# A change to a kernel

A Trainium2 kernel in raw Bass. Each change is traced through the code before it is run; then its result is given, and at the end why.

## The inputs

From the reference program:

~~~python
kernel_name = 'mk_cond_resid_d1_seqx_r4_ac04f9'
~~~

The reference program's inputs, by name, type and shape:

~~~text
x: float32 [32, 64, 1024]
cond_512: float32 [32, 128]
L0_cond_weights: float32 [4, 64, 64, 3]
L0_cond_biases: float32 [4, 64]
L0_cond_mod_w: float32 [4, 64, 128]
L0_cond_mod_b: float32 [4, 64]
~~~

## The kernel

This version passes the check below. Parts that the changes do not touch are left out, as marked.

~~~python
from contextlib import ExitStack
import concourse.bass as bass
from concourse import mybir
F32 = mybir.dt.float32
ACT = mybir.ActivationFunctionType
ALU = mybir.AluOpType
AX_X = mybir.AxisListType.X
P = 128
BLUR = (1, 3, 3, 1)
BLURS = (1, 6, 15, 20, 15, 6, 1)
V_A0, V_B0, V_E1, V_E2, V_D3, V_SB1, V_SB2, NVEC = range(8)
W_S0, W_D3, W_C, W_E2, W_A0, NPV = range(6)
def modulated_conv_kernel(nc, x, cond, weights, biases, mod_w, mod_b, out):
    B, C, L = x.shape
    LAYERS, _, _, K = weights.shape
    STYLE = cond.shape[1]
    PAIRS = B // 2
    SCALE2 = 1.0 / (C * K * K)
    SCALE = float(SCALE2 ** 0.5)
    EPS = 1e-8
    BP = B + 2
    NR, NF, NH = 3, 5, 7
    EDGE = 3
    XW = L + 6
    NO, NE = 259, 260
    NM, NQ = 256, 128
    BASE = 508
    LATE = 4
    NX, NO_T, NW = 5, 7, 3
    ctx = ExitStack()
    with ctx:
        def sb(name, shape, dt=F32):
            return ctx.enter_context(nc.sbuf_tensor(name, shape, dt))
        def ps(name, shape):
            return ctx.enter_context(nc.psum_tensor(name, shape, F32))
        def sem(name):
            return ctx.enter_context(nc.semaphore(name))
        def bufs(make, name, n, *a):
            return [make(f"{name}{s}", *a) for s in range(n)]
        ident = sb("ident", [P, P])
        wn = sb("wn", [C, LAYERS, C, K])
# ... lines 42 to 44 left out
        biases2 = sb("biases2", [P, 2, LAYERS])
        mbias, bias = biases2[:, 0], biases2[:, 1]
        mwT = sb("mwT", [P, LAYERS, C])
        cT = sb("cT", [P, B])
        style = sb("style", [P, LAYERS, B])
        style2 = sb("style2", [C, LAYERS, B])
        wsq = sb("wsq", [C, LAYERS, C, K])
# ... lines 52 to 57 left out
        dm = sb("dm", [P, LAYERS, B])
        vec = sb("vec", [P, NVEC, BP])
        pvec = sb("pvec", [P, NPV, PAIRS])
        cid2 = sb("cid2", [C, 12, C])
# ... lines 62 to 73 left out
        o_st = sb("o_st", [P, 3, C])
        xe = sb("xe", [C, 2, B, 8])
        xse = sb("xse", [C, 2, B, 8])
        x0e = sb("x0e", [P, 2, B, 7])
        ye = sb("ye", [P, 2, B, 6])
        ze = sb("ze", [P, 2, B, 5])
        yc = sb("yc", [P, B])
        zc = sb("zc", [P, B])
        oe = sb("oe", [C, B, 2, EDGE])
        oep = sb("oep", [P, PAIRS, 2, EDGE])
        xin = bufs(sb, "xin", NX, [P, XW])
        w0s = bufs(sb, "w0s", 2, [P, K, C])
# ... lines 86 to 109 left out
        x_loaded = bufs(sem, "x_loaded", NX)
        put = {n: sem(f"put_{n}") for n in ("styleT", "bias", "w0T", "w2T", "wsumT", "style", "demod",
                                            "GT", "FT", "oT", "x0e", "ye", "ze", "oe", "yc", "zc", "oc")}
        coef_made = sem("coef_made")
        blur_step = sem("blur_step")
        copied = {n: sem(f"copied_{n}") for n in ("styleT", "wsumT", "w0T", "G_mv", "V_st", "F_st", "w2T", "o_st")}
        made = {n: sem(f"made_{n}") for n in ("cid", "bias", "wsum", "style2", "dt", "s0", "e2", "e1", "a0", "vec", "y_st", "z_st",
                                              "zc", "xse", "x0e", "ye", "ze", "yc", "c", "oe", "oep", "F_dup", "e_read")}
        dve_step = sem("dve_step")
        act_step = sem("act_step")
# ... lines 120 to 124 left out
        ud_made = sem("ud_made")
        uu_made = sem("uu_made")
        A_made = sem("A_made")
        R_done = sem("R_done")
        R_evac = sem("R_evac")
        H_done = sem("H_done")
        H_evac = sem("H_evac")
        H_added = sem("H_added")
        H_sums1 = sem("H_sums1")
        H_sums = sem("H_sums")
        H_placed = sem("H_placed")
        H_crossed = sem("H_crossed")
        m2_done = sem("m2_done")
        m1_done = sem("m1_done")
        mid_done = sem("mid_done")
        m13_done = sem("m13_done")
        t_made = sem("t_made")
        s_made = sem("s_made")
        e_made = sem("e_made")
        z_made = sem("z_made")
        out_made = sem("out_made")
        z_scaled = sem("z_scaled")
        x_added = sem("x_added")
        edge_put = sem("edge_put")
        stored = bufs(sem, "stored", NO_T)
        def wait(eng, s, value):
            if value > 0:
                eng.wait_ge(s, value)
        def sum_blocks(eng, p):
            eng.wait_ge(H_added, p + 1)
            w = Hw[p % NW]
            eng.tensor_tensor(w[:, 0, 9:6:-1], w[:, 0, 2:7:2], w[:, 0, 1:6:2], ALU.add).then_inc(H_sums1, 1)
            eng.tensor_tensor(w[:, 0, 12:14], w[:, 0, 6:1:-4], w[:, 0, 4::-4], ALU.add).then_inc(H_sums, 1)
            eng.wait_ge(H_sums1, p + 1)
            eng.tensor_tensor(w[:, 0, 10], w[:, 0, 7], w[:, 0, 8], ALU.add).then_inc(H_sums, 1)
            eng.tensor_tensor(w[:, 0, 11], w[:, 0, 9], w[:, 0, 0], ALU.add).then_inc(H_sums, 1)
        def col(v, n):
            return vec[:, v, n:n + 1]
        def pcol(v, p):
            return pvec[:, v, p:p + 1]
        block = ctx.enter_context(nc.Block())
        @block.gpsimd
        def _(pool):
            pool.memset(ident[:], 0.0).then_inc(zeroed, 1)
            pool.wait_ge(zeroed, 1)
            pool.affine_select(out=ident[:], in_=ident[:], compare_op=ALU.not_equal, fill=1.0, base=0,
                               pattern=[[-1, P]], channel_multiplier=1).then_inc(ident_made, 1)
            for t in (z_st, xe, x0e, ye, ze, y_st):
                pool.memset(t[:], 0.0).then_inc(zeroed, 1)
            for j, v in enumerate(BLUR):
# ... lines 175 to 177 left out
            V = wn[:, 2].rearrange("o i k -> o k i")
# ... lines 179 to 182 left out
            pool.wait_ge(w_loaded, 16)
            pool.wait_ge(zeroed, 7)
            pool.wait_ge(coef_made, len(BLUR))
            n = len(BLUR)
            for k in range(K):
                pool.tensor_tensor(prod[:, k], wn[:, 1, :, k].unsqueeze(1).to_broadcast([C, n, C]),
                                   coef[:].to_broadcast([C, n, C]), ALU.mult).then_inc(blur_step, 1)
            for k in range(K):
                pool.wait_ge(blur_step, K + k)
                pool.tensor_tensor(y_st[0:C, k:k + n], y_st[0:C, k:k + n], prod[:, k], ALU.add).then_inc(blur_step, 1)
            pool.wait_ge(blur_step, 2 * K)
            pool.tensor_copy(y_st[C:P, 4:6], y_st[0:C, 2:4]).then_inc(made["y_st"], 1)
            pool.wait_ge(copied["F_st"], 1)
            pool.tensor_copy(F_st[C:P, NF:], F_st[0:C, 0:3]).then_inc(made["F_dup"], 1)
            pool.wait_ge(copied["w2T"], 1)
            for dst, k in ((z_st[C:P, 0, 0:C], 0), (z_st[0:C, 1, 0:C], 1), (z_st[0:C, 1, C:P], 0),
                           (z_st[C:P, 1, 0:C], 2), (z_st[C:P, 1, C:P], 1), (z_st[0:C, 2, C:P], 2)):
                pool.tensor_copy(dst, w2T[:, k]).then_inc(made["z_st"], 1)
            pool.wait_ge(made["s0"], 1)
            pool.wait_ge(e_loaded, 32)
            for side in range(2):
                pool.tensor_tensor(xse[:, side], xe[:, side],
                                   style[0:C, 0, :].unsqueeze(2).to_broadcast([C, B, 8]), ALU.mult)\
                    .then_inc(made["xse"], 1)
            def put_edges(p):
                pool.wait_ge(made["oep"], 2)
                wait(pool, stored[p % NO_T], 32 * (p // NO_T))
                ends = ot[p % NO_T][:]
                ends = bass.AP(ends.tensor, ends.offset, [list(ends.ap[0]), [L - EDGE, 2], [1, EDGE]])
                pool.tensor_copy(ends, oep[:, p]).then_inc(edge_put, 1)
            def place_H(p):
                w = Hw[p % NW]
                pool.wait_ge(H_sums, 3 * (p + 1))
                pool.tensor_copy(w[C:P, 1], w[0:C, 0]).then_inc(H_placed, 1)
                pool.wait_ge(H_placed, 2 * p - 1)
                pool.tensor_copy(w[0:C, 1], w[C:P, 0]).then_inc(H_placed, 1)
                pool.wait_ge(H_placed, 2 * p)
            for p in range(-1, PAIRS):
                if p == LATE - 1:
                    for q in range(LATE):
                        put_edges(q)
                if p >= LATE:
                    put_edges(p)
                if p + 2 < PAIRS:
                    sum_blocks(pool, p + 2)
                    place_H(p + 2)
            p = PAIRS - 2
            n = (L - 2 * EDGE) // 2
            pool.wait_ge(stored[p % NO_T], 32 * (p // NO_T))
            i0 = EDGE + n
            pool.wait_ge(z_scaled, 1)
            pool.tensor_tensor(ot[p % NO_T][:, i0:i0 + n], z_sb[p % 2][:, 1, 1:1 + n], xin[p % NX][:, i0 + 1:i0 + 1 + n],
                               ALU.add).then_inc(x_added, 1)
        @block.sync
        def _(sp):
            sp.dma_start(mwn[:], mod_w.rearrange("(t l) c s -> (l c) t s", t=2)).then_inc(mw_loaded, 16)
            sp.dma_start(wn[:], weights.rearrange("l o i k -> o l i k")).then_inc(w_loaded, 16)
            def load(p, h):
                of = slice(h * L // 2, (h + 1) * L // 2)
                wait(sp, le_done, p - NX + 1)
                wait(sp, out_made, p - NX + 1)
                sp.dma_start(xin[p % NX][:, 1 + of.start:1 + of.stop],
                             x[2 * p:2 * p + 2, :, of].rearrange("a c l -> (a c) l")).then_inc(x_loaded[p % NX], 16)
            def store(p, h):
                of = slice(h * L // 2, (h + 1) * L // 2)
                if p < PAIRS - 2:
                    sp.wait_ge(out_made, p + 1)
                elif p == PAIRS - 2 and h:
                    sp.wait_ge(x_added, 1)
                else:
                    sp.wait_ge(out_made, p + 1 + h)
                sp.wait_ge(edge_put, p + 1)
                sp.dma_start(out[2 * p:2 * p + 2, :, of].rearrange("a c l -> (a c) l"), ot[p % NO_T][:, of])\
                    .then_inc(stored[p % NO_T], 16)
# ... lines 257 to 260 left out
            sp.wait_ge(zeroed, 3)
            sp.dma_start(xe[:, 0, :, 1:8], x[:, :, 0:7].rearrange("b c n -> c b n")).then_inc(e_loaded, 16)
            sp.dma_start(xe[:, 1, :, 0:7], x[:, :, L - 7:L].rearrange("b c n -> c b n")).then_inc(e_loaded, 16)
            between = (1, 4, 7)
            others = [p for p in range(PAIRS) if p not in between]
# ... lines 266 to 286 left out
        def _(pe):
            def taps_transposed(l, bank, c0):
                for k in range(K):
                    ins = pe.matmul(bank[0:C, c0 + k * C:c0 + (k + 1) * C], wn[:, l, :, k], ident[0:C, 0:C],
                                    start=True, stop=True)
                return ins
            def blurred_taps(l, bank, cid, n):
                for k in range(K):
                    for h in range(2):
                        b0 = 2 + h - k
                        ins = pe.matmul(bank[h * C:(h + 1) * C, 0:n * C], wn[:, l, :, k],
                                        cid[:, b0:b0 + 2 * n - 1:2, :], start=(k == 0), stop=(k == K - 1),
                                        skip_group_check=True)
                return ins
            b_m13 = [p_m13[:, h].rearrange("p a n -> p (a n)") for h in range(2)]
            pe.wait_ge(warm_made, 1)
# ... lines 303 to 312 left out
            for h in range(2):
                ins = pe.matmul(p_le[h * C:(h + 1) * C, 1, 0:2 * LAYERS], bn[:], ident[0:2 * LAYERS, 0:2 * LAYERS],
                                start=True, stop=True)
            ins.then_inc(put["bias"], 1)
            pe.wait_ge(copied["styleT"], 1)
            for l in range(LAYERS):
                ins = pe.matmul(p_m2[0:C, 1, l * B:(l + 1) * B], mwT[:, l], cT[:], start=True, stop=True)
            ins.then_inc(put["style"], 1)
            pe.wait_ge(w_loaded, 16)
            taps_transposed(0, b_m13[0], 0).then_inc(put["w0T"], 1)
# ... lines 323 to 335 left out
            ins.then_inc(put["demod"], 1)
            def layer0(p, bank, n, first, done):
                for k in range(K):
                    for s in range(2):
                        rows = slice(s * C, (s + 1) * C)
                        for h in range(2):
                            i0 = h * BASE + first + k
                            ins = pe.matmul(bank[h * C:(h + 1) * C, s, 0:n], w0s[p % 2][rows, k, :],
                                            xin[p % NX][rows, i0:i0 + 2 * n - 1:2], start=(k == 0),
                                            stop=(k == K - 1), skip_group_check=True)
                ins.then_inc(done, 1)
            def layer0_odd(p):
                pe.wait_ge(w0s_made, p + 1)
                pe.wait_ge(x_loaded[p % NX], 32 * (p // NX + 1))
                wait(pe, uo_made, p)
                if p > 0:
                    pe.wait_ge(R_evac, 2 * (p + 1))
                wait(pe, e_made, p - 1)
                layer0(p, p_lo, NO, 1, lo_done)
            def layer0_even(p):
                wait(pe, ud_made, p)
                wait(pe, H_evac, min(p + 1, PAIRS))
                wait(pe, H_added, min(p + 1, PAIRS))
                layer0(p, p_le, NE, 0, le_done)
            def compose_R(p):
# ... lines 361 to 363 left out
                for b, (even, odd) in enumerate((((slice(0, 3, 2), 0, 2), (slice(1, 2), 0, 1)),
                                                 ((slice(1, 2), 1, 1), (slice(0, 3, 2), 0, 2)),
                                                 ((slice(0, 3, 2), 1, 2), (slice(1, 3), 1, 2)))):
                    for s in range(2):
                        rows = slice(s * C, (s + 1) * C)
                        for h, (blocks, to, n) in enumerate((even, odd)):
                            ins = pe.matmul(p_R[h * C:(h + 1) * C, s, to * C:(to + n) * C], V_st[rows, K - 1 - b, :],
# ... lines 371 to 373 left out
            def compose_H(p):
# ... lines 375 to 378 left out
                def part(bank, row, s, f, a, n, to, **k):
                    rows = slice(row * C, (row + 1) * C)
                    return pe.matmul(bank[s * C:(s + 1) * C, to * C:(to + n) * C], F_st[rows, f, :],
                                     R_sb[s][rows, a:a + n].rearrange("p a c -> p (a c)"), skip_group_check=True, **k)
                for c in range(NF):
                    for s in range(2):
                        part(p_H, 0, s, c, 0, 2 if c < 3 else 3, c, start=(c == 0), stop=(c == NF - 1))
                        if c < NF - 1:
                            part(p_Ho, 1, s, c, 0, 2, c + 1, start=(c == 0), stop=False)
# ... lines 388 to 393 left out
            def tap(p, h, s, blk):
                return Hw[p % NW][h * C:(h + 1) * C, 0 if h == s else 1, blk, :]
            def product(p, bank, j, blocks):
                for k, blk in enumerate(blocks):
                    for s in range(2):
                        for h in range(2):
                            ins = pe.matmul(bank(h)[s * C:(s + 1) * C], tap(p, h, s, blk),
                                            u[p % 2][h * C:(h + 1) * C, s, j, k:k + NM], start=(k == 0),
                                            stop=(k == len(blocks) - 1), skip_group_check=True)
                return ins
            def part(p, bank, blocks, moving):
                for k, blk in enumerate(blocks):
                    for s in range(2):
                        for h in range(2):
                            ins = pe.matmul(bank(h)[s * C:(s + 1) * C], tap(p, h, s, blk),
                                            moving(slice(h * C, (h + 1) * C), s, k), start=(k == 0),
                                            stop=(k == len(blocks) - 1), skip_group_check=True)
                return ins
            def product_2(p):
                if p == 0:
                    pe.wait_ge(H_crossed, 2)
                else:
                    pe.wait_ge(H_placed, 2 * p)
                pe.wait_ge(uo_made, p + 1)
# ... lines 418 to 425 left out
            def product_1(p):
                if p < PAIRS - 1:
                    wait(pe, z_made, 2 * p)
                bank = p_m13[:, :, 0] if p < PAIRS - 1 else p_le[:, :, 0:NM]
                ww = uu[p % 2]
                part(p, lambda h: bank[:, h, 0::2], (6, 2), lambda rows, s, k: ww[rows, s, 0, 0, k:k + NQ])
                part(p, lambda h: bank[:, h, 1::2], (4, 0), lambda rows, s, k: ww[rows, s, 0, 1, k:k + NQ])\
                    .then_inc(m1_done, 1)
            def product_1_mid(p):
                pe.wait_ge(ud_made, p + 1)
                pe.wait_ge(uo_made, min(p + 2, PAIRS))
                pe.wait_ge(R_evac, 2 * min(p + 3, PAIRS))
                wait(pe, e_made, p)
                w = u[p % 2]
                part(p, lambda h: p_lo[:, h, 2 * NQ:3 * NQ], (12, 13),
                     lambda rows, s, k: w[rows, s, 0, 2 * k + 1:2 * k + 2 * NQ:2]).then_inc(mid_done, 1)
            def product_3(p):
                wait(pe, z_made, 2 * p)
                product(p, lambda h: p_m13[:, h, 1, 0:NM], 2, (5, 3, 1)).then_inc(m13_done, 1)
            p_e = p_m2[:, 0]
            def edge_x0():
                pe.wait_ge(made["xse"], 2)
                pe.wait_ge(zeroed, 7)
                for k in range(K):
                    for side in range(2):
                        ins = pe.matmul(p_e[side * C:(side + 1) * C, 0:B * 6], w0T[0:C, k, :],
                                        xse[:, side, :, k:k + 6], start=(k == 0), stop=(k == K - 1),
                                        skip_group_check=True)
                ins.then_inc(put["x0e"], 1)
            def edge_y():
                pe.wait_ge(made["x0e"], 1)
                pe.wait_ge(made["y_st"], 1)
                for k, rows in ((0, P), (2, C)):
                    c = 4 - 2 * k
                    ins = pe.matmul(p_e[:, 0:2 * B * 5], y_st[0:rows, c:c + 2, :].rearrange("p a c -> p (a c)"),
                                    x0e[0:rows, :, :, k:k + 5], start=(k == 0), stop=(k == 2))
                ins.then_inc(put["ye"], 1)
            def edge_z():
                pe.wait_ge(made["ye"], 1)
                for k in range(3):
                    ins = pe.matmul(p_e[:, 0:2 * B * 4], z_st[:, k, :], ye[:, :, :, k:k + 4],
                                    start=(k == 0), stop=(k == 2))
                ins.then_inc(put["ze"], 1)
            def edge_out():
                pe.wait_ge(made["ze"], 1)
                for k in range(3):
                    for side in range(2):
                        ins = pe.matmul(p_e[side * C:(side + 1) * C, 0:B * EDGE], o_st[:, k, :],
                                        ze[:, side, :, k:k + EDGE], start=(k == 0), stop=(k == 2),
                                        skip_group_check=True)
                ins.then_inc(put["oe"], 1)
            layer0_odd(0)
            layer0(0, p_le, NE, 0, le_done)
            pe.wait_ge(copied["V_st"], 2)
            compose_R(0)
            pe.wait_ge(made["cid"], 1)
            pe.wait_ge(made["dt"], 2)
            blurred_taps(1, p_m2[:, 1], cid2, NF).then_inc(put["FT"], 1)
            taps_transposed(2, b_m13[0], 256).then_inc(put["w2T"], 1)
            pe.wait_ge(made["vec"], 1)
            for k in range(K):
                ins = pe.matmul(p_m2[0:C, 0, 0:B], wn[:, 1, :, k], vec[0:C, V_B0, 0:B], start=(k == 0),
                                stop=(k == K - 1))
            ins.then_inc(put["yc"], 1)
            pe.wait_ge(copied["F_st"], 1)
            compose_H(0)
            compose_R(1)
            blurred_taps(3, b_m13[1], cid1, 3).then_inc(put["oT"], 1)
            layer0_odd(1)
            compose_H(1)
            pe.wait_ge(made["z_st"], 6)
            pe.wait_ge(made["yc"], 1)
            pe.wait_ge(copied["w2T"], 1)
            for k in range(3):
                ins = pe.matmul(p_m13[:, 0, 0, 0:B], z_st[:, k, :], yc[:], start=(k == 0), stop=(k == 2))
            ins.then_inc(put["zc"], 1)
            edge_x0()
# ... lines 503 to 510 left out
            for p in range(PAIRS):
# ... lines 512 to 516 left out
                if p < 4:
                    pe.wait_ge(made["e_read"], 2 * (p + 1))
                product_2(p)
                if p == 0:
# ... lines 521 to 535 left out
        def _(act):
            def copy(o, a, signal=act_step):
                act.activation(o, a, ACT.Copy).then_inc(signal, 1)
# ... lines 539 to 546 left out
            def copy_both(o, a, signal):
                copy(o[0:C], a)
                copy(o[C:P], a, signal)
# ... lines 550 to 553 left out
            def scale_w0(p):
                wait(act, le_done, p - 1)
                act.activation(w0s[p % 2][:], w0T[:], ACT.Copy, scale=pcol(W_S0, p)).then_inc(w0s_made, 1)
            def make_A(p):
                wait(act, R_done, p)
                act.activation(A_sb[:, 0:K], G_mv[:], ACT.Copy, scale=pcol(W_E2, p)).then_inc(A_made, 1)
            def evac_R(p):
                act.wait_ge(R_done, p + 1)
                wait(act, H_done, p)
                for s in range(2):
                    act.activation(R_sb[s][:], p_R[:, s, 0:NR * C].rearrange("p (a c) -> p a c", c=C),
                                   ACT.Copy, scale=col(V_E1, p * 2 + s)).then_inc(R_evac, 1)
            def evac_odd(p):
                act.wait_ge(lo_done, p + 1)
                wait(act, m13_done, p - 1)
                act.activation(u[p % 2][:, :, 1, 0:NO], p_lo[:, :, 0:NO], ACT.Copy).then_inc(uo_made, 1)
            def evac_H(p):
                act.wait_ge(H_done, p + 1)
                wait(act, m13_done, p - NW + 1)
                wait(act, H_placed, 2 * (p - NW))
                act.activation(Hw[p % NW][:, 0, 0:NH], p_H[:, 0:NH * C].rearrange("p (a c) -> p a c", c=C), ACT.Copy,
                               scale=pcol(W_A0, p)).then_inc(H_evac, 1)
            def scale_2(p):
                act.wait_ge(m2_done, p + 1)
                wait(act, s_made, p - 1)
                act.activation(t_sb[p % 2][:], p_m2[:, :, 0:NQ], ACT.Identity, bias=pcol(W_C, p))\
                   .then_inc(t_made, 1)
# ... lines 581 to 595 left out
            act.activation(F_st[:, 0:NF], p_m2[:, 1, 0:NF * C].rearrange("p (a c) -> p a c", c=C), ACT.Copy,
                           scale=1.0 / 32).then_inc(copied["F_st"], 1)
            make_A(1)
            act.wait_ge(put["w2T"], 1)
# ... lines 600 to 606 left out
            act.activation(o_st[:], p_m13[:, 1, 0, 0:3 * C].rearrange("p (a c) -> p a c", c=C), ACT.Copy,
                           scale=0.125).then_inc(copied["o_st"], 1)
            evac_odd(1)
            act.wait_ge(H_sums, 3)
# ... lines 611 to 627 left out
            act.wait_ge(z_made, 2 * (p + 1))
            act.activation(z_sb[p % 2][:, 1], z_sb[p % 2][:, 1], ACT.Copy, scale=pcol(W_D3, p)).then_inc(z_scaled, 1)
        @block.vector
        def _(dve):
            n_step = [0]
            n_made = {}
            last = [None]
            def step(ins, name=None):
                if name:
                    ins.then_inc(made[name], 1)
                    n_made[name] = n_made.get(name, 0) + 1
                    last[0] = (made[name], n_made[name])
                else:
                    n_step[0] += 1
                    ins.then_inc(dve_step, 1)
                    last[0] = (dve_step, n_step[0])
            def then():
                dve.wait_ge(*last[0])
            def tt(o, a, b, op, name=None):
                step(dve.tensor_tensor(o, a, b, op), name)
            def ts(o, a, s1, s2=None, op0=ALU.mult, op1=ALU.bypass, name=None):
                if s2 is None:
                    step(dve.tensor_scalar(o, a, s1, None, op0), name)
                else:
                    step(dve.tensor_scalar(o, a, s1, s2, op0, op1), name)
            def stt(o, a, s1, b, op0, op1, name=None):
                step(dve.scalar_tensor_tensor(out=o, in0=a, scalar=s1, in1=b, op0=op0, op1=op1), name)
            dve.memset(pe_warm[:], 0.0).then_inc(warm_made, 1)
# ... lines 656 to 664 left out
            for cid, coefs in ((cid2, BLURS), (cid1, BLUR)):
                for j, v in enumerate(coefs):
                    ts(cid[:, 2 + j], ident[0:C, 0:C], float(v),
                       name="cid" if cid is cid1 and j == len(coefs) - 1 else None)
            dve.wait_ge(w_loaded, 16)
            tt(wsq[:], wn[:], wn[:], ALU.mult)
            then()
            step(dve.tensor_reduce(wsum[:], wsq[:], AX_X, ALU.add), "wsum")
            dve.wait_ge(put["bias"], 1)
            ts(biases2[:].rearrange("p j l -> p (j l)"), p_le[:, 1, 0:2 * LAYERS], 1.0, name="bias")
            dve.wait_ge(put["style"], 1)
            dve.wait_ge(made["bias"], 1)
            dve.wait_ge(padded, NX + 1)
            for rows in (slice(0, C), slice(C, P)):
                tt(style[rows], p_m2[0:C, 1, 0:LAYERS * B].rearrange("p (l b) -> p l b", b=B),
                   mbias[0:C].unsqueeze(2).to_broadcast([C, LAYERS, B]), ALU.add)
            then()
            tt(style2[:], style[0:C], style[0:C], ALU.mult, "style2")
            ts(pvec[0:C, W_S0], style[0:C, 0, 0:B:2], 1.0)
            ts(pvec[C:P, W_S0], style[C:P, 0, 1:B:2], 1.0, name="s0")
            def make_diffs(p):
                dve.wait_ge(le_done, p + 1)
                dve.wait_ge(uo_made, p + 1)
                wait(dve, m13_done, p - 1)
                even = p_le[:, :, 0:NO]
                even = bass.AP(even.tensor, even.offset, [list(even.ap[0]), list(even.ap[1]), [1, 2], [1, NO]])
                dve.tensor_tensor(u[p % 2][:, :, 0:3:2, 0:NO], even,
                                  u[p % 2][:, :, 1, 0:NO].unsqueeze(2).to_broadcast([P, 2, 2, NO]), ALU.subtract)\
                   .then_inc(ud_made, 1)
            def sum_taps(p):
                dve.wait_ge(H_evac, p + 1)
                w = Hw[p % NW]
                dve.scalar_tensor_tensor(out=w[:, 0, 1:6], in0=p_Ho[:, C:6 * C].rearrange("p (a c) -> p a c", c=C),
                                         scalar=pcol(W_A0, p), in1=w[:, 0, 1:6], op0=ALU.mult, op1=ALU.add)\
                   .then_inc(H_added, 1)
            def make_uu(p):
                dve.wait_ge(uo_made, p + 1)
                dve.wait_ge(ud_made, p + 1)
                wait(dve, m13_done, p - 1)
                for s in range(2):
                    even = u[p % 2][:, s, 0:2, 0:NO:2]
                    even = bass.AP(even.tensor, even.offset, [list(even.ap[0]), list(even.ap[1]), [2, 2], [2, NQ + 1]])
                    dve.tensor_tensor(uu[p % 2][:, s], even,
                                      u[p % 2][:, s, 0:2, 1:NO:2].unsqueeze(2).to_broadcast([P, 2, 2, NQ + 1]),
                                      ALU.subtract).then_inc(uu_made, 1)
            def add_parts(p):
                dve.wait_ge(t_made, p + 1)
                wait(dve, z_made, 2 * (p - 1))
                dve.tensor_tensor(s_sb[p % 2][:].rearrange("p h (j b) -> p h b j", b=2),
                                  p_m2[:, :, NQ:3 * NQ].rearrange("p h (b j) -> p h b j", b=2),
                                  t_sb[p % 2][:].unsqueeze(2).to_broadcast([P, 2, 2, NQ]), ALU.add).then_inc(s_made, 1)
            def add_mid(p):
                dve.wait_ge(mid_done, p + 1)
                dve.wait_ge(s_made, p + 1)
                wait(dve, z_made, 2 * p)
                dve.tensor_tensor(e_sb[:].rearrange("p h (j b) -> p h b j", b=2),
                                  p_lo[:, :, 2 * NQ:3 * NQ].unsqueeze(2).to_broadcast([P, 2, 2, NQ]),
                                  s_sb[p % 2][:].rearrange("p h (j b) -> p h b j", b=2), ALU.add).then_inc(e_made, 1)
            def finish(p):
                def parity(a, part, add):
                    dve.tensor_tensor(z_sb[p % 2][:, :, a::2], part, add[:], ALU.add).then_inc(z_made, 1)
                last = p == PAIRS - 1
                if last:
                    dve.wait_ge(m1_done, p + 1)
                else:
                    dve.wait_ge(m13_done, p + 1)
                dve.wait_ge(e_made, p + 1)
                wait(dve, out_made, p - 1)
                even = p_le[:, :, 0:NM] if last else p_m13[:, :, 0]
                parity(0, even, e_sb)
                if last:
                    dve.wait_ge(m13_done, p + 1)
                parity(1, p_m13[:, :, 1], s_sb[p % 2])
            def add_x(p):
                dve.wait_ge(z_made, 2 * (p + 1))
                wait(dve, stored[p % NO_T], 32 * (p // NO_T))
                n = (L - 2 * EDGE) // 2
                if p >= PAIRS - 2:
                    for h in range(2 if p == PAIRS - 1 else 1):
                        i0 = EDGE + h * n
                        dve.scalar_tensor_tensor(out=ot[p % NO_T][:, i0:i0 + n], in0=z_sb[p % 2][:, h, h:h + n],
                                                 scalar=pcol(W_D3, p), in1=xin[p % NX][:, i0 + 1:i0 + 1 + n],
                                                 op0=ALU.mult, op1=ALU.add).then_inc(out_made, 1)
                    return
                z = z_sb[p % 2][:]
                z = bass.AP(z.tensor, z.offset, [list(z.ap[0]), [2 * NM + EDGE + n - (EDGE + BASE), 2], [1, n]])
                dve.scalar_tensor_tensor(out=ot[p % NO_T][:, EDGE:L - EDGE].rearrange("p (h n) -> p h n", h=2), in0=z,
                                         scalar=pcol(W_D3, p),
                                         in1=xin[p % NX][:, EDGE + 1:L - EDGE + 1].rearrange("p (h n) -> p h n", h=2),
                                         op0=ALU.mult, op1=ALU.add).then_inc(out_made, 1)
            def bc(v, rows, width):
                return vec[rows, v, 0:B].unsqueeze(2).to_broadcast([rows.stop - rows.start, B, width])
            lo, all_ = slice(0, C), slice(0, P)
            def edge(dst, src, rows, width, scale, offset, name, times=1.0):
                d = [dst[:, side, :, 1 - side:1 - side + width] for side in range(2)]
                for side in range(2):
                    tt(d[side], src(side, width), bc(scale, rows, width), ALU.mult, "e_read")
                then()
                for side in range(2):
                    stt(d[side], bc(offset, rows, width), times, d[side], ALU.mult, ALU.add,
                        name if side and name else None)
            def one_after_the_other(side, width):
                return p_m2[:, 0, side * B * width:(side + 1) * B * width].rearrange("p (b n) -> p b n", n=width)
            def one_below_the_other(side, width):
                return p_m2[side * C:(side + 1) * C, 0, 0:B * width].rearrange("p (b n) -> p b n", n=width)
            def edge_x0():
                dve.wait_ge(put["x0e"], 1)
                edge(x0e[0:C], one_below_the_other, lo, 6, V_A0, V_B0, None)
                then()
                ts(x0e[C:P, :, :, 0:6], x0e[0:C, :, :, 1:7], 1.0, name="x0e")
            def edge_y():
                dve.wait_ge(put["ye"], 1)
                edge(ye, one_after_the_other, all_, 5, V_E1, V_SB1, None, 2.0)
                then()
                stt(ye[0:C, 0, :, 1], vec[0:C, V_SB1, 0:B], -0.25, ye[0:C, 0, :, 1], ALU.mult, ALU.add)
                stt(ye[C:P, 1, :, 4], vec[C:P, V_SB1, 0:B], -0.25, ye[C:P, 1, :, 4], ALU.mult, ALU.add, "ye")
            def edge_z():
                dve.wait_ge(put["ze"], 1)
                edge(ze, one_after_the_other, all_, 4, V_E2, V_SB2, "ze")
            def edge_out():
                dve.wait_ge(put["oe"], 1)
                for op in range(3):
                    for side in range(2):
                        d = oe[:, :, side, :]
                        if op == 0:
                            tt(d, one_below_the_other(side, EDGE), bc(V_D3, lo, EDGE), ALU.mult, "e_read")
                        elif op == 1:
                            ts(d, d, bias[0:C, 3:4], op0=ALU.add)
                        else:
                            first = 4 if side else 1
                            tt(d, d, xe[:, side, :, first:first + EDGE], ALU.add, "oe" if side else None)
                    then()
                for s in range(2):
                    ts(oep[s * C:(s + 1) * C], oe[:, s:B:2], 1.0, name="oep")
            dve.wait_ge(put["demod"], 1)
            for rows in (slice(0, C), slice(C, P)):
                ts(dt_[rows], p_m2[0:C, 0, 256:256 + LAYERS * B].rearrange("p (l b) -> p l b", b=B), SCALE2, EPS,
                   ALU.mult, ALU.add, "dt")
            dve.wait_ge(sqrt_done, 1)
            def demodulation(l0, l1):
                of = slice(l0, l1)
                step(dve.reciprocal(dr[:, of], dq[:, of]))
                then()
                tt(da[:, of], dr[:, of], dt_[:, of], ALU.mult)
                then()
                stt(da[:, of], da[:, of], -0.5 * SCALE, dr[:, of], ALU.mult, ALU.mult)
                then()
                stt(dm[:, of], da[:, of], 1.5 * SCALE, dr[:, of], ALU.add, ALU.mult)
                then()
            halves = [(slice(s * C, (s + 1) * C), slice(s, B, 2)) for s in range(2)]
            demodulation(2, 3)
            for s, (rows, of) in enumerate(halves):
                tt(pvec[rows, W_E2], style[rows, 3, of], dm[rows, 2, of], ALU.mult, "e2" if s else None)
            tt(vec[:, V_E1, 0:B], style[:, 2, :], style[:, 1, :], ALU.mult, "e1")
            demodulation(0, 2)
            make_diffs(0)
            for s, (rows, of) in enumerate(halves):
                tt(pvec[rows, W_A0], dm[rows, 1, of], dm[rows, 0, of], ALU.mult, "a0" if s else None)
            ts(vec[:, V_B0, 0:B], dm[:, 1, :], bias[:, 0:1], name="vec")
            make_uu(0)
            demodulation(3, 4)
            ts(vec[:, V_SB1, 0:B], style[:, 2, :], bias[:, 1:2])
            sum_taps(0)
            then()
            dve.wait_ge(put["yc"], 1)
            for rows in (slice(0, C), slice(C, P)):
                tt(yc[rows], p_m2[0:C, 0, 0:B], vec[0:C, V_E1, 0:B], ALU.mult)
            then()
            stt(yc[:], vec[:, V_SB1, 0:B], 2.0, yc[:], ALU.mult, ALU.add, "yc")
            sum_blocks(dve, 0)
            dve.wait_ge(H_sums, 3)
            dve.tensor_scalar(Hw[0][C:P, 1], Hw[0][0:C, 0], 1.0, None, ALU.mult).then_inc(H_crossed, 1)
            tt(vec[:, V_E2, 0:B], style[:, 3, :], dm[:, 2, :], ALU.mult)
            ts(vec[:, V_SB2, 0:B], style[:, 3, :], bias[:, 2:3])
            tt(vec[:, V_A0, 0:B], dm[:, 1, :], dm[:, 0, :], ALU.mult)
            for rows, of in halves:
                ts(pvec[rows, W_D3], dm[rows, 3, of], 1.0)
            ts(vec[:, V_D3, 0:B], dm[:, 3, :], 1.0)
            for rows, of in halves:
                stt(pvec[rows, W_C], dt_[rows, 3, of], 1.0 / SCALE2, dm[rows, 3, of], ALU.mult, ALU.mult)
            then()
            dve.wait_ge(put["zc"], 1)
            tt(zc[:], p_m13[:, 0, 0, 0:B], vec[:, V_E2, 0:B], ALU.mult)
            then()
            tt(zc[:], zc[:], vec[:, V_SB2, 0:B], ALU.add, "zc")
            sum_taps(1)
            dve.wait_ge(zeroed, 7)
            edge_x0()
            dve.wait_ge(put["oc"], 1)
            for s, (rows, of) in enumerate(halves):
                stt(pvec[rows, W_C], pvec[rows, W_C], bias[rows, 3:4], p_m13[rows, 1, 0, of], ALU.mult, ALU.add, "c")
            for p in range(PAIRS):
                if p + 1 < PAIRS:
# ... lines 858 to 872 left out
_INS = ["x", "cond_512", "L0_cond_weights", "L0_cond_biases", "L0_cond_mod_w", "L0_cond_mod_b"]
def kernel(**inputs):
# ... lines 875 to 880 left out
    for name in _INS:
        a = _np.ascontiguousarray(inputs[name])
        arrays[f"in_{name}_dram"] = a
        args.append(nc.dram_tensor(f"in_{name}_dram", a.shape, _mybir.dt.from_np(a.dtype), kind="ExternalInput").ap())
    shape = inputs["x"].shape
    args.append(nc.dram_tensor("out_0_dram", shape, _mybir.dt.float32, kind="ExternalOutput").ap())
    modulated_conv_kernel(nc, *args)
    r = _run(nc, [arrays], core_ids=[0])
    return r.results[0]["out_0_dram"]
~~~

## The check

Each version is built for the chip and then run in the instruction-level simulator with its race detector on. The run must end, and the outputs must be finite and agree with the reference within bounds. A version can fail by a data race, a semaphore race, a deadlock, NaN or inf, wrong values, a read of memory that it has not written, or a refusal by the build. The simulator fills memory that was never written with NaN and refuses most reads of bytes that still belong to an earlier tile.

## Change 1, to the kernel above

~~~diff
--- before.py
+++ after.py
@@ -8,7 +8,7 @@
 P = 128
 BLUR = (1, 3, 3, 1)
 BLURS = (1, 6, 15, 20, 15, 6, 1)
-V_A0, V_B0, V_E1, V_E2, V_D3, V_SB1, V_SB2, NVEC = range(8)
+V_A0, V_B0, V_E1, V_E2, V_D3, V_SB1, V_SB2, V_SQ1, NVEC = range(9)
 W_S0, W_D3, W_C, W_E2, W_A0, NPV = range(6)
 def modulated_conv_kernel(nc, x, cond, weights, biases, mod_w, mod_b, out):
     B, C, L = x.shape
@@ -146,6 +146,7 @@
         z_scaled = sem("z_scaled")
         x_added = sem("x_added")
         edge_put = sem("edge_put")
+        edge_added = sem("edge_added")
         stored = bufs(sem, "stored", NO_T)
         def wait(eng, s, value):
             if value > 0:
@@ -204,6 +205,43 @@
                 pool.tensor_tensor(xse[:, side], xe[:, side],
                                    style[0:C, 0, :].unsqueeze(2).to_broadcast([C, B, 8]), ALU.mult)\
                     .then_inc(made["xse"], 1)
+            n_edge = [0]
+            def edge_step(ins):
+                n_edge[0] += 1
+                ins.then_inc(edge_added, 1)
+                pool.wait_ge(edge_added, n_edge[0])
+            def add_offset(dst, v, width):
+                rows = dst.shape[0]
+                for side in range(2):
+                    d = dst[:, side, :, 1 - side:1 - side + width]
+                    edge_step(pool.tensor_tensor(d, d, vec[0:rows, v, 0:B].unsqueeze(2).to_broadcast([rows, B, width]),
+                                                 ALU.add))
+            def finish_x0():
+                pool.wait_ge(made["e_read"], 2)
+                add_offset(x0e[0:C], V_B0, 6)
+                pool.tensor_copy(x0e[C:P, :, :, 0:6], x0e[0:C, :, :, 1:7]).then_inc(made["x0e"], 1)
+                pool.wait_ge(made["x0e"], 1)
+            def finish_y():
+                pool.wait_ge(made["e_read"], 4)
+                add_offset(ye[:], V_SB1, 5)
+                for rows, side, n in ((slice(0, C), 0, 1), (slice(C, P), 1, 4)):
+                    pool.tensor_tensor(ye[rows, side, :, n], ye[rows, side, :, n], vec[rows, V_SQ1, 0:B], ALU.add)\
+                        .then_inc(made["ye"], 1)
+                    pool.wait_ge(made["ye"], 2 if side else 1)
+            def finish_z():
+                pool.wait_ge(made["e_read"], 6)
+                add_offset(ze[:], V_SB2, 4)
+                edge_step(pool.tensor_tensor(xe[:], xe[:], bias[0:C, 3:4].unsqueeze(1).unsqueeze(1)
+                                             .to_broadcast([C, 2, B, 8]), ALU.add))
+            def finish_out():
+                pool.wait_ge(made["e_read"], 8)
+                for side in range(2):
+                    d = oe[:, :, side, :]
+                    first = 4 if side else 1
+                    edge_step(pool.tensor_tensor(d, d, xe[:, side, :, first:first + EDGE], ALU.add))
+                for h in range(2):
+                    pool.tensor_copy(oep[h * C:(h + 1) * C], oe[:, h:B:2]).then_inc(made["oep"], 1)
+                    pool.wait_ge(made["oep"], h + 1)
             def put_edges(p):
                 pool.wait_ge(made["oep"], 2)
                 wait(pool, stored[p % NO_T], 32 * (p // NO_T))
@@ -218,7 +256,14 @@
                 pool.tensor_copy(w[0:C, 1], w[C:P, 0]).then_inc(H_placed, 1)
                 pool.wait_ge(H_placed, 2 * p)
             for p in range(-1, PAIRS):
+                if p == 0:
+                    finish_x0()
+                if p == 1:
+                    finish_y()
+                if p == 2:
+                    finish_z()
                 if p == LATE - 1:
+                    finish_out()
                     for q in range(LATE):
                         put_edges(q)
                 if p >= LATE:
@@ -461,13 +506,13 @@
                                     x0e[0:rows, :, :, k:k + 5], start=(k == 0), stop=(k == 2))
                 ins.then_inc(put["ye"], 1)
             def edge_z():
-                pe.wait_ge(made["ye"], 1)
+                pe.wait_ge(made["ye"], 2)
                 for k in range(3):
                     ins = pe.matmul(p_e[:, 0:2 * B * 4], z_st[:, k, :], ye[:, :, :, k:k + 4],
                                     start=(k == 0), stop=(k == 2))
                 ins.then_inc(put["ze"], 1)
             def edge_out():
-                pe.wait_ge(made["ze"], 1)
+                pe.wait_ge(edge_added, 6)
                 for k in range(3):
                     for side in range(2):
                         ins = pe.matmul(p_e[side * C:(side + 1) * C, 0:B * EDGE], o_st[:, k, :],
@@ -752,50 +797,27 @@
                                          scalar=pcol(W_D3, p),
                                          in1=xin[p % NX][:, EDGE + 1:L - EDGE + 1].rearrange("p (h n) -> p h n", h=2),
                                          op0=ALU.mult, op1=ALU.add).then_inc(out_made, 1)
-            def bc(v, rows, width):
-                return vec[rows, v, 0:B].unsqueeze(2).to_broadcast([rows.stop - rows.start, B, width])
-            lo, all_ = slice(0, C), slice(0, P)
-            def edge(dst, src, rows, width, scale, offset, name, times=1.0):
-                d = [dst[:, side, :, 1 - side:1 - side + width] for side in range(2)]
+            def scale_edge(stage, p_stage, dst, scale, width):
+                rows = dst.shape[0]
+                dve.wait_ge(put[stage], 1)
                 for side in range(2):
-                    tt(d[side], src(side, width), bc(scale, rows, width), ALU.mult, "e_read")
-                then()
-                for side in range(2):
-                    stt(d[side], bc(offset, rows, width), times, d[side], ALU.mult, ALU.add,
-                        name if side and name else None)
+                    tt(dst[:, side, :, 1 - side:1 - side + width], p_stage(side, width),
+                       vec[0:rows, scale, 0:B].unsqueeze(2).to_broadcast([rows, B, width]), ALU.mult, "e_read")
             def one_after_the_other(side, width):
                 return p_m2[:, 0, side * B * width:(side + 1) * B * width].rearrange("p (b n) -> p b n", n=width)
             def one_below_the_other(side, width):
                 return p_m2[side * C:(side + 1) * C, 0, 0:B * width].rearrange("p (b n) -> p b n", n=width)
             def edge_x0():
-                dve.wait_ge(put["x0e"], 1)
-                edge(x0e[0:C], one_below_the_other, lo, 6, V_A0, V_B0, None)
-                then()
-                ts(x0e[C:P, :, :, 0:6], x0e[0:C, :, :, 1:7], 1.0, name="x0e")
+                scale_edge("x0e", one_below_the_other, x0e[0:C], V_A0, 6)
             def edge_y():
-                dve.wait_ge(put["ye"], 1)
-                edge(ye, one_after_the_other, all_, 5, V_E1, V_SB1, None, 2.0)
-                then()
-                stt(ye[0:C, 0, :, 1], vec[0:C, V_SB1, 0:B], -0.25, ye[0:C, 0, :, 1], ALU.mult, ALU.add)
-                stt(ye[C:P, 1, :, 4], vec[C:P, V_SB1, 0:B], -0.25, ye[C:P, 1, :, 4], ALU.mult, ALU.add, "ye")
+                scale_edge("ye", one_after_the_other, ye[:], V_E1, 5)
             def edge_z():
-                dve.wait_ge(put["ze"], 1)
-                edge(ze, one_after_the_other, all_, 4, V_E2, V_SB2, "ze")
+                scale_edge("ze", one_after_the_other, ze[:], V_E2, 4)
             def edge_out():
                 dve.wait_ge(put["oe"], 1)
-                for op in range(3):
-                    for side in range(2):
-                        d = oe[:, :, side, :]
-                        if op == 0:
-                            tt(d, one_below_the_other(side, EDGE), bc(V_D3, lo, EDGE), ALU.mult, "e_read")
-                        elif op == 1:
-                            ts(d, d, bias[0:C, 3:4], op0=ALU.add)
-                        else:
-                            first = 4 if side else 1
-                            tt(d, d, xe[:, side, :, first:first + EDGE], ALU.add, "oe" if side else None)
-                    then()
-                for s in range(2):
-                    ts(oep[s * C:(s + 1) * C], oe[:, s:B:2], 1.0, name="oep")
+                for side in range(2):
+                    tt(oe[:, :, side, :], one_below_the_other(side, EDGE),
+                       vec[0:C, V_D3, 0:B].unsqueeze(2).to_broadcast([C, B, EDGE]), ALU.mult, "e_read")
             dve.wait_ge(put["demod"], 1)
             for rows in (slice(0, C), slice(C, P)):
                 ts(dt_[rows], p_m2[0:C, 0, 256:256 + LAYERS * B].rearrange("p (l b) -> p l b", b=B), SCALE2, EPS,
@@ -823,14 +845,15 @@
             ts(vec[:, V_B0, 0:B], dm[:, 1, :], bias[:, 0:1], name="vec")
             make_uu(0)
             demodulation(3, 4)
-            ts(vec[:, V_SB1, 0:B], style[:, 2, :], bias[:, 1:2])
+            ts(vec[:, V_SB1, 0:B], style[:, 2, :], bias[:, 1:2], 2.0, ALU.mult, ALU.mult)
             sum_taps(0)
             then()
             dve.wait_ge(put["yc"], 1)
             for rows in (slice(0, C), slice(C, P)):
                 tt(yc[rows], p_m2[0:C, 0, 0:B], vec[0:C, V_E1, 0:B], ALU.mult)
             then()
-            stt(yc[:], vec[:, V_SB1, 0:B], 2.0, yc[:], ALU.mult, ALU.add, "yc")
+            tt(yc[:], vec[:, V_SB1, 0:B], yc[:], ALU.add, "yc")
+            ts(vec[:, V_SQ1, 0:B], vec[:, V_SB1, 0:B], -0.125)
             sum_blocks(dve, 0)
             dve.wait_ge(H_sums, 3)
             dve.tensor_scalar(Hw[0][C:P, 1], Hw[0][0:C, 0], 1.0, None, ALU.mult).then_inc(H_crossed, 1)
~~~

### Trace

1. Inventory.
- Constants: adds `V_SQ1`, so `vec` gains one row of BP floats.
- Semaphores: adds `edge_added`.
- Pool helpers: `finish_x0`, `finish_y`, `finish_z`, `finish_out` touch x0e, ye, ze, xe, oe, oep, vec and bias.
- Pool loop: calls them at p = 0, 1, 2 and LATE-1 = 3.
- PE: `edge_z` waits `made["ye"]` for 2; `edge_out` waits `edge_added` for 6.
- DVE: edge stages shrink to the PSUM-reading multiplies, signalled by `e_read`.
- DVE: V_SB1 is doubled, the yc update becomes a plain add, and V_SQ1 = V_SB1 * -0.125.

2. Arithmetic. Is any factor lost? Formerly ye gained 2.0 times style*bias, and two of its columns -0.25 times it. Now V_SB1 holds 2*style*bias, so `add_offset(ye[:], V_SB1, 5)` adds the same. V_SQ1 = -0.125 * 2 = -0.25 times the product, also the same. yc formerly used 2.0*V_SB1; `tt(yc[:], vec[:, V_SB1, 0:B], yc[:], ALU.add, "yc")` matches. The corrected columns are still (0:C, side 0, col 1) and (C:P, side 1, col 4). No printed reader of V_SB1 keeps the old scale.

3. Output edge. The old result was oe*D3 + bias + xe. Now `finish_z` adds bias[0:C, 3:4] to all of xe, and `finish_out` adds xe columns 1:4 (side 0) or 4:7 (side 1). The sum is equal up to rounding. Does anything need xe unbiased afterwards? xse reads it earlier on Pool. PE's `edge_x0` waits `made["xse"]` for 2, and `finish_z` waits e_read for 6, which descends from that matmul. The xe DMAs are covered by `pool.wait_ge(e_loaded, 32)`. The write comes after every old-value reader.

4. Who writes each vec row before Pool reads it? V_B0 is written with `name="vec"` long before DVE's `edge_x0`; V_SB1 and V_SQ1 before it too; V_SB2 before the `then()` ahead of the zc step. All precede the first e_read on DVE. The Trainium skill's TensorE page calls DVE strict FIFO, yet the VectorE page warns that a same-engine read can still be stale without a semaphore. So the question is whether these writes are finished when Pool sees e_read. V_SB2's row is followed by later DVE steps whose `then()` waits passed, such as the one before `dve.wait_ge(put["zc"], 1)`, and the zc additions. V_SQ1's write is followed by the same waits, and V_B0 by demodulation(3, 4)'s. They are complete before any e_read. bias has `made["bias"]`, waited by DVE itself. These reads are ordered.

5. DVE operands after removed waits. `scale_edge` reads V_A0, V_E1, V_E2 and V_D3. V_A0, V_E2 and V_D3 are written before the `then()` preceding the zc wait, V_E1 earlier. After the shortened `edge_x0`, the next printed steps read pvec W_C, also covered by that `then()`. `dve.tensor_scalar` with a [P,1] pointer and immediate 2.0 is the form already used with two scalars. V_SQ1 reads V_SB1 after `then()` on its step. Closed.

6. `finish_x0` by hand. DVE writes x0e[0:C] for both sides, e_read = 2. Pool waits 2, adds V_B0 to side 0 (edge_added 1, waited) and side 1 (2, waited), then copies x0e[0:C, :, :, 1:7] to x0e[C:P, :, :, 0:6]. That copy moves data between different Q7 cores. The GPSIMD page warns that consecutive Pool instructions are no barrier between cores; `pool.wait_ge(edge_added, n_edge[0])` inside `edge_step` is the required completion wait. PE `edge_y` waits `made["x0e"]` for 1, after both parts.

7. `finish_y`. e_read 4; two adds take edge_added to 3, 4; two column adds take made["ye"] to 1, 2, each waited. PE waits 2. Would a wait for 1 have let rows C:P through early? Yes, but the change raised it to 2. ze: edge_added 5, 6, then the xe add gives 7. `pe.wait_ge(edge_added, 6)` can be met only after ze's second side, since every increment is waited before the next issues. Only Pool increments this semaphore, so no ambiguous wait.

8. `finish_out`. e_read 8; oe adds give 8, 9, waited; then oep halves with h:B:2, the second across cores after its input was waited, giving made["oep"] 1, 2. `put_edges` still waits 2. DVE no longer increments x0e, ye or oep, so none of these has two sources, and DVE's `then()` counters for e_read agree with 8 increments.

9. Legality. Pool operands are all SBUF; PSUM reads remain on DVE. `x0e[C:P, :, :, 0:6]` and the xe add have at most three free dimensions, as does DVE's passing [P,2,2,NO] tensor_tensor; bias [C,1] becomes [C,1,1,1] and broadcasts to [C,2,B,8]. Partition starts are 0 or C. In-place adds use identical patterns. In SBUF, `vec` grows by one row of BP floats, 136 bytes a partition.

10. PSUM. PE overwrites p_m2[:, 0] in the next stage. `edge_z` formerly inherited order from DVE's ye writes; now made["ye"] descends from e_read 4, which follows DVE's two bank reads. `edge_out` inherits from e_read 6 likewise. `if p < 4` with e_read 2*(p+1) guards product_2. The bank remains guarded.

11. Can Pool's new blocking form a cycle?
- Pool p = -1: sum_blocks(1), place_H(1), which need H_added 2. PE has compose_H(1) before its loop and DVE has sum_taps(1) before its `edge_x0`.
- Pool p = 0: e_read 2, already free of place_H; then place_H(2) needs compose_H(2).
- Pool p = 1: e_read 4 needs x0e, given above. PE waits e_read 4 before product_2(1), which needs H_placed 2 from p = -1.
- Pool p = 2: e_read 6 needs ye from p = 1, hence place_H(2). product_2(2) needs H_placed 4, from p = 0.
- Pool p = 3: e_read 8 needs ze, hence place_H(3). product_2(3) needs H_placed 6, from p = 1.

The new requirement is that compose_H(2) and sum_taps(2) precede `edge_z`, and those of pair 3 precede `edge_out`, on PE and DVE. The loop bodies placing these calls are left out. product_2 waits put `edge_z` no later than iteration 2's start, while `layer0_even(p)` waits H_evac p+1, indicating compose_H runs about two pairs ahead. No cycle follows from printed lines.

12. Later trips. For p >= 4, `put_edges(p)` is unchanged; the wait for oep at p = 3 existed already. evac_H(5) needs H_placed 4, made at p = 0. No new stall ring appears.

13. Weighing. No fault was found. The riskiest new access is the cross-core copy of x0e, closed by `edge_step`'s wait. The remaining doubt is the omitted call order behind step 11. The forecast is a pass.

Verdict before the run: it passes the check (chance of passing: 87 in 100).

### Result

The version passed the check. It also gave the right result on a Trainium2 chip.

## Why change 1 passed

A near version failed with a data race:

~~~text
RaceCondition: Serialization hazard (Pool instruction with Q7 core 0 writing SBUF partitions 64-79 then Pool instruction with Q7 core 4 writing SBUF partitions 64-79): the earlier instruction is Pool instruction #44 and engine Pool is only synchronized with Pool instructions through #43 when the current instruction issues; two Q7 cores both reading, or both writing, the same 16 SBUF partitions at the same time can corrupt data and hang the Pool engine (seen on trn2 hardware). Make the Pool engine wait for the earlier instruction's completion before it issues the current one.
Earlier instruction:
[cut]
~~~

From that version to this one:

~~~diff
--- before.py
+++ after.py
@@ -221,4 +221,5 @@
                 add_offset(x0e[0:C], V_B0, 6)
                 pool.tensor_copy(x0e[C:P, :, :, 0:6], x0e[0:C, :, :, 1:7]).then_inc(made["x0e"], 1)
+                pool.wait_ge(made["x0e"], 1)
             def finish_y():
                 pool.wait_ge(made["e_read"], 4)
@@ -227,4 +228,5 @@
                     pool.tensor_tensor(ye[rows, side, :, n], ye[rows, side, :, n], vec[rows, V_SQ1, 0:B], ALU.add)\
                         .then_inc(made["ye"], 1)
+                    pool.wait_ge(made["ye"], 2 if side else 1)
             def finish_z():
                 pool.wait_ge(made["e_read"], 6)
~~~

The easiest place to break is a change of start partition between Pool instructions. `pool.tensor_copy(x0e[C:P, :, :, 0:6], x0e[0:C, :, :, 1:7])` has an output that starts at partition 64, so core 0 writes partitions 64-79. The following Pool work is `sum_blocks`, whose `w[:, 0, ...]` outputs start at 0 and cover all 128 partitions, so core 4 writes 64-79. Its `eng.wait_ge(H_added, p + 1)` does not wait for the copy. The added `pool.wait_ge(made["x0e"], 1)` does.

The near version lacked that wait and `pool.wait_ge(made["ye"], 2 if side else 1)`. Its message names exactly this pattern: core 0, then core 4, both writing 64-79. The pair is likely the x0e copy and the first add of `sum_blocks`, since that place comes first in Pool's order. The `ye[C:P, ...]` add followed by `sum_blocks` at p = 1 has the same shape.

The GPSIMD page supports it by saying that consecutive Pool instructions are no barrier between cores. Counting cores from the operand's start partition is the settled rule. `finish_out` keeps to it with `pool.wait_ge(made["oep"], h + 1)`.

The trace in hindsight. The forecast was right, but the deciding hazard was not closed. Step 6 weighed only the copy's input and stopped before the wait after the copy.
- Step 6, "That copy moves data between different Q7 cores": false. Input start 0 and output start 64 both use cores 0-3, and cores 0-3 also wrote x0e[0:C].
- Step 8, "the second across cores": false for the same reason; the oep half from oe[0:C] stays on cores 0-3.
- Step 13 therefore names the wrong closing line; the risk lies after the copy, closed by `pool.wait_ge(made["x0e"], 1)`.

- Step 5, "is the form already used with two scalars": false for the printed code, whose only other two-scalar call gives two immediates, `SCALE2, EPS`. That step also lists V_D3 under `scale_edge`, but V_D3 is read in `edge_out`. Neither slip bears on the result.

Step 7 recorded the ye waits without asking what follows them. Steps 11 and 12 leaned on left-out loop bodies; the pass settles their deadlock doubt for this build.

To carry over. When work moves to the Pool engine, follow each instruction with an operand that starts at partition 64 to the next Pool instruction with an operand of the same direction (both read, or both written) that starts at 0 and spans those partitions, and find a completion wait or an explicit drain between them. A wait on the copy's inputs does not cover this.
